# A change to a kernel

A Trainium2 kernel in raw Bass. Each change is traced through the code before it is run; then its result is given, and at the end why.

## The inputs

From the reference program:

~~~python
kernel_name = 'mk_adj_preln_d2_adj_r2_5f3689'
~~~

The reference program's inputs, by name, type and shape:

~~~text
x: float32 [4096, 128]
adj: float32 [4096, 4096]
L0_gnn_weight: float32 [128, 128]
L0_gnn_bias: float32 [128]
L1_gnn_context: float32 [4096, 256]
L1_gnn_W_common: float32 [128, 256]
L1_gnn_w_left: float32 [128]
L1_gnn_b_left: float32 []
L1_gnn_w_right: float32 [128]
L1_gnn_b_right: float32 []
~~~

## The kernel

This version passes the check below. Parts that the changes do not touch are left out, as marked.

~~~python
import math
from contextlib import ExitStack
import concourse.bass as bass
from concourse import mybir
F32 = mybir.dt.float32
F16 = mybir.dt.float16
BF16 = mybir.dt.bfloat16
I8 = mybir.dt.int8
ALU = mybir.AluOpType
ACT = mybir.ActivationFunctionType
AX_X = mybir.AxisListType.X
RMAX = bass.bass_isa.ReduceOp.max
P = 128
Q = 32
NQ = P // Q
L = 4
CH = L * P
XSLOTS = 4
HB = 2
HALVES = L // HB
TSLOTS = 4
XT_AHEAD = 4
BESIDE = 8
LOW, HIGH = range(NQ // 2), range(NQ // 2, NQ)
MIN_NORM2 = 1e-30
MAX_NORM = 1.0 - 1e-5
ARTANH_RIM = 6.103033822758835
ARTANH_CLIP = 1.0 - 1e-7
LN_EPS = 1e-5
SLOPE = 0.2
SCALE = 4096.0
class Steps:
    def __init__(self, eng, sem, base=0):
        self.eng, self.sem, self.base, self.n = eng, sem, base, 0
    def __call__(self, ins):
        self.n += 1
        ins.then_inc(self.sem, 1)
        self.eng.wait_ge(self.sem, self.base + self.n)
def bass_two_graph_layers(nc, x, adj, weight, bias, context, w_common, w_left, b_left, w_right, b_right, out):
    N, D = x.shape
    C = context.shape[1]
    NK = N // P
    NC = N // CH
    TH = NC * HALVES
    GW = 2 * D + 2
    assert D == P and NC % 2 == 0 and NC >= 4 and w_common.shape == (P, C)
    with ExitStack() as ctx:
        def sb(name, shape, dt):
            return ctx.enter_context(nc.sbuf_tensor(name, shape, dt))
        def sem(name):
            return ctx.enter_context(nc.semaphore(name))
        mask = sb("mask", [P, NC, NK, CH], I8)
        h2_room = sb("h2_room", [P, NK * D * 4], I8)
        XT_BYTES = NK * D * 4
        phase_1_bytes = XT_BYTES + XSLOTS * CH * L * 4 + TSLOTS * CH * 4
        phase_2_bytes = 2 * NK * GW * 2 + 3 * 2 * L * CH * 2
        room = sb("room", [P, max(phase_1_bytes, phase_2_bytes) + CH * 4], I8)
# ... lines 58 to 69 left out
        def view(tensor, offset, shape, dt):
            size = {F32: 4, F16: 2, BF16: 2}[dt]
            n = 1
            for s in shape:
                n *= s
            v = tensor[:, offset:offset + n * size].bitcast(dt)
            if len(shape) == 2:
                v = v.rearrange("p (a b) -> p a b", a=shape[0])
            if len(shape) == 3:
                v = v.rearrange("p (a b c) -> p a b c", a=shape[0], b=shape[1])
            return v
        o = 0
        xt = view(room, o, [NK, D], F32)
        o += NK * D * 4
        loaded = view(room, o, [XSLOTS, L * NQ, L * Q], F32)
        o += XSLOTS * CH * L * 4
        turned = view(room, o, [TSLOTS, CH], F32)
        o = room.shape[1] - CH * 4
        support_T = view(room, o, [CH], F32)
        half_slot = L * CH * 2
        nl_at = XT_BYTES
        assert nl_at == 4 * half_slot and (NC - XSLOTS) % XSLOTS == 0
        nl_even = view(room, nl_at, [CH], F32)
        o = nl_at + CH * 4
        G = [None, None]
# ... lines 95 to 113 left out
        def tmp(shape):
            n = 4
            for d in shape:
                n *= d
            place[0] -= n
            assert place[0] >= NK * CH
            return view(scratch, place[0], shape, F32)
# ... lines 121 to 129 left out
        ps = ctx.enter_context(nc.psum_tensor("ps", [P, 8, 512], F32))
# ... lines 131 to 135 left out
        nl_dram = nc.dram_tensor("neg_left", (NK, P), F32, kind="Internal").ap()
        weights_in, context_weights_in = sem("weights_in"), sem("context_weights_in")
        x_in_sem, cx_in = [sem(f"x_loaded_{l}") for l in range(L)], [sem(f"context_loaded_{l}") for l in range(L)]
        zeroed, ident_made, powers_made = sem("ident_zeroed"), sem("ident_made"), sem("powers_made")
        adj_in = [sem(f"adj_loaded_{s}") for s in range(XSLOTS)]
        block_turned, block_multiplied, half_signed = sem("block_turned"), sem("block_multiplied"), sem("half_signed")
        dve_step, pool_step, weight_heads, weights_summed = (sem("dve_step"), sem("pool_step"), sem("weight_heads"),
                                                            sem("weights_summed"))
# ... lines 144 to 152 left out
        tangent_scales, fb_ready, xt_ready = sem("tangent_scales"), sem("fb_ready"), sem("xt_ready")
# ... lines 154 to 173 left out
        def nodes(t):
            return t.rearrange("(s b l q) d -> s b q l d", b=NQ, l=L, q=Q)
        x_n, out_n = nodes(x), nodes(out)
        x_l, cx_l = (t.rearrange("(s b l q) d -> l b q s d", b=NQ, l=L, q=Q) for t in (x, context))
        adj_n = adj.rearrange("(s r p) (g b j) -> s g b p r j", r=CH // Q, p=Q, b=NQ, j=L * Q)
        def pick(view_, c):
            if isinstance(c, int):
                return view_[c]
            v = view_[bass.ds(c, 1)]
            names = "abdefg"[:len(v.shape) - 1]
            return v.rearrange(f"z {' '.join(names)} -> (z {names[0]}) {' '.join(names[1:])}")
        def chunked(eng, chunk):
            chunk(0, 0)
            chunk(1, 1)
            with eng.Fori(1, NC // 2) as pair:
                chunk(pair * 2, 0)
                chunk(pair * 2 + 1, 1)
        def cols(t, start, n):
            return t[:, start:start + n] if isinstance(start, int) else t[:, bass.ds(start, n)]
        def nl_count(c, parity):
            if isinstance(c, int):
                return 16 * (c // 2 + 1)
            return c * 8 + (8 if parity else 16)
        def slot(c, g):
            return g % 3 if isinstance(c, int) and c == 0 else (3, 4, 0, 1)[g % 4]
        def compared_by_dve(c, g):
            return L if isinstance(c, int) and c == 0 and g == 0 else HB
        def by_l(t, l, j=None):
            v = t.rearrange("p (s l) d -> p l s d", l=L)[:, l]
            return v if j is None else v[:, j * L:(j + 1) * L]
        def cols_l(t, l, j=None):
            v = t.rearrange("p (s l) -> p l s", l=L)[:, l]
            return v if j is None else v[:, j * L:(j + 1) * L]
        groups = [(u // 2, u % 2, [L * s + u // 2 for s in range(L * (u % 2), L * (u % 2) + L)])
                  for u in range(NK // L)]
        NG = len(groups)
# ... lines 210 to 212 left out
        def _(sp):
            def load_nodes(t, src, into, blocks):
                for l in range(L):
                    for b in blocks:
                        sp.dma_start(by_l(t, l)[b * Q:(b + 1) * Q], src[l, b]).then_inc(into[l], 16)
            load_nodes(x_in, x_l, x_in_sem, LOW)
            def store_x1(p):
                sp.wait_ge(x1_ready, p + 1)
                os = pick(out_n, p)
                for b in range(NQ):
                    sp.dma_start(os[b], xk[b * Q:(b + 1) * Q]).then_inc(x1_stored, 16)
            def load_x(p):
                if not (isinstance(p, int) and p == 0):
                    sp.wait_ge(x1_stored, p * (16 * NQ))
                    sp.wait_ge(h2_ready, p)
                xs = pick(x_n, p)
                for b in range(NQ):
                    sp.dma_start(xk[b * Q:(b + 1) * Q], xs[b]).then_inc(xk_loaded, 16)
            def load(c, _):
                rows = pick(adj_n, c)
                for g in range(NC):
                    if not (isinstance(c, int) and c == 0 and g < XSLOTS):
                        sp.wait_ge(block_turned, c * NK + L * (g - XSLOTS + 1))
                    for b in LOW:
                        sp.dma_start(loaded[b * Q:(b + 1) * Q, g % XSLOTS], rows[g, b]).then_inc(
                            adj_in[g % XSLOTS], 16)
                    if isinstance(c, int) and c == 0 and g == XSLOTS - 1:
                        load_nodes(cx, cx_l, cx_in, range(NQ))
                    if g == 1 and not (isinstance(c, int) and c < 2):
                        store_x1(c - 2)
                    if g == 3 and not (isinstance(c, int) and c < 1):
                        load_x(c - 1)
            def neg_left_row(c, parity):
                sp.dma_start(nl[parity], (nl_dram[c * L:(c + 1) * L] if isinstance(c, int) else
                                          nl_dram[bass.ds(c * L, L)]).rearrange("(a l) p -> a (l p)", a=1)
                             .broadcast_to([P, CH])).then_inc(nl_loaded[parity], 16)
            chunked(sp, load)
            sp.wait_ge(nl_stored, 16)
            sp.wait_ge(block_turned, NC * NK - (XSLOTS - 1) * L)
            neg_left_row(0, 0)
            store_x1(NC - 2)
            load_x(NC - 1)
            def rows_out(p):
                os = pick(out_n, p)
                for b in range(NQ):
                    sp.dma_start(x1k[b * Q:(b + 1) * Q], os[b]).then_inc(x1_loaded, 16)
                sp.wait_ge(y_ready, p + 1)
                for b in range(NQ):
                    sp.dma_start(os[b], y[b * Q:(b + 1) * Q]).then_inc(out_stored, 16)
            def chunk_of_phase_2(c, parity):
                sp.wait_ge(parts_ready, c * NC - NC)
                neg_left_row(c, parity)
                rows_out(c - 2)
            store_x1(NC - 1)
            neg_left_row(1, 1)
            sp.wait_ge(x1_stored, NC * 16 * NQ)
            sp.wait_ge(rest_ready, NK)
            sp.wait_ge(rest0_ready, NC)
# ... lines 271 to 273 left out
            rows_out(NC - 2)
            for b in range(NQ):
                sp.dma_start(x1k[b * Q:(b + 1) * Q], out_n[NC - 1, b]).then_inc(x1_loaded, 16)
            for l in range(0, L, 2):
                sp.wait_ge(y_ready, NC + l // 2)
                for b in range(NQ):
                    sp.dma_start(out_n[NC - 1, b][:, l:l + 2], y[b * Q:(b + 1) * Q, l:l + 2]).then_inc(out_stored, 16)
            sp.wait_ge(out_stored, (NC + 1) * 16 * NQ)
        @block.gpsimd
        def _(pool):
# ... lines 284 to 299 left out
            def power(dst, src, exponent):
                n = src.shape[1]
                return nc.gpsimd.tensor_tensor(dst, src, exponent.broadcast_to([P, n]), ALU.pow)
            def square_h(u):
                l, j, ks = groups[u]
                pool.wait_ge(h_ready, L * (u + 1))
                nc.gpsimd.tensor_tensor(by_l(x_in, l, j), by_l(h, l, j), by_l(h, l, j), ALU.mult).then_inc(h_squared, 1)
            for l in range(L):
# ... lines 308 to 313 left out
                if 0 < l < L - 1:
                    square_h(l - 1)
            for u in range(NG + 1):
                if L - 2 <= u < NG:
                    square_h(u)
                if u >= 2 and u % 2 == 0:
# ... lines 320 to 327 left out
            def left_or_right(w, part):
                ks = slice(part * BESIDE, (part + 1) * BESIDE)
                if w == 0 and part == 0:
                    pool.wait_ge(v_copied, 1)
                    pool.wait_ge(roots_asked, 1)
                    for l in range(L):
                        pool.wait_ge(cx_in[l], 16 * NQ)
                side(nc.gpsimd.tensor_tensor(products, cx[:, ks, :],
                                             v_rows[:, w, :].unsqueeze(1).broadcast_to([P, BESIDE, C]), ALU.mult))
# ... lines 337 to 341 left out
            def sums_and_rows():
                side(tt(r_col[:], lr[:, 1, :], wlr[:, 3:4].broadcast_to([P, NK]), ALU.add))
                side(tt(lr[:, 0, :], lr[:, 0, :], wlr[:, 2:3].broadcast_to([P, NK]), ALU.add))
                side(tt(neg_l, constants[:, 2:3].broadcast_to([P, NK]), lr[:, 0, :], ALU.subtract))
                pool.dma_start(nl_dram.rearrange("k p -> p k"), neg_l, allow_slow_non_contiguous=True).then_inc(
                    nl_stored, 16)
            def largest():
                for k in range(1, NK):
                    so_far = r_col[:, 0:1] if k == 1 else extreme[:, k % 2:k % 2 + 1]
                    side(nc.gpsimd.tensor_scalar(extreme[:, 1 - k % 2:2 - k % 2], r_col[:, k:k + 1], so_far, None,
                                                 ALU.max))
                nc.gpsimd.partition_all_reduce(extreme[:, 2:3], extreme[:, NK % 2:NK % 2 + 1], P, RMAX).then_inc(
                    rmax_all, 1)
                pool.wait_ge(rmax_all, 1)
            def exponents():
                R = extreme[:, 2:3].broadcast_to([P, NK])
                pool.wait_ge(nl_stored, 16)
                side(tt(a_col, lr[:, 0, :], R, ALU.add))
                side(tt(s1_col, r_col[:], R, ALU.subtract))
                side(tt(b_col, a_col, constants[:, 0:1].broadcast_to([P, NK]), ALU.mult))
                side(tt(s0_col, s1_col, constants[:, 0:1].broadcast_to([P, NK]), ALU.mult))
                nc.gpsimd.tensor_scalar(lr[:, 0, :], a_col, 0.0, None, ALU.max)
                side(nc.gpsimd.tensor_scalar(extreme, a_col, 0.0, SLOPE, ALU.min, ALU.mult))
                side(tt(lr[:, 0, :], lr[:, 0, :], extreme, ALU.add))
                side(tt(a_col, a_col, lr[:, 0, :], ALU.subtract))
                side(tt(b_col, b_col, lr[:, 0, :], ALU.subtract))
            def exponentials(n):
                two = factors[:, 2 * n:2 * n + 2, :].rearrange("p a k -> p (a k)")
                side(nc.gpsimd.tensor_tensor(two, euler[:].broadcast_to([P, 2 * NK]), two, ALU.pow))
                if n == 1:
                    nc.gpsimd.tensor_tensor(two, two, constants[:, 1:2].broadcast_to([P, 2 * NK]), ALU.mult).then_inc(
                        factors_ready, 1)
# ... lines 374 to 376 left out
            def beside(n=1):
                for _ in range(n):
                    if parts:
                        f, args = parts.pop(0)
                        f(*args)
            pool.wait_ge(xt_ready, NK)
            beside()
            def norms(p):
                pool.wait_ge(sums_ready, p + 1)
                nc.gpsimd.tensor_tensor(post[:, 8:16], post[:, 0:8], powers[:], ALU.pow).then_inc(norms_ready, 1)
            def inverse_std(p):
                pool.wait_ge(var_ready, p + 1)
                nc.gpsimd.tensor_tensor(post[:, 48:52], post[:, 40:44], powers[:, 0:L], ALU.pow).then_inc(std_ready, 1)
# ... lines 390 to 414 left out
            def last_steps(c, parity):
                step = Steps(pool, pool_step, c)
                pool.wait_ge(recip_ready, c + 1)
                if not (isinstance(c, int) and c == 0):
                    pool.wait_ge(out_stored, c * (16 * NQ))
                step(nc.gpsimd.tensor_tensor(y, summed[:, :, 0:D], summed[:, :, D:2 * D], ALU.add))
                ins = nc.gpsimd.tensor_tensor(y, y, post[:, 52:52 + L].unsqueeze(2).broadcast_to([P, L, D]), ALU.mult)
                ins.then_inc(summed_read, 1)
                pool.wait_ge(y_relu, c + 1)
                pool.wait_ge(x1_loaded, c * (16 * NQ) + 16 * NQ)
                nc.gpsimd.tensor_tensor(y, y, x1k, ALU.add).then_inc(y_ready, 1)
            last_steps(0, 0)
# ... lines 427 to 432 left out
        def _(pe):
# ... lines 434 to 437 left out
            pe.matmul(ps_W[:, P:P + 1], W_in, hb_colv, start=True, stop=True).then_inc(small_turned, 1)
            for u in range(NG + 1):
                if u < NG:
                    pe.wait_ge(h_ready, L * (u + 1))
                    if u >= 2:
# ... lines 443 to 461 left out
            def turn_support(p):
                pe.wait_ge(support_copied, p + 1)
                if not (isinstance(p, int) and p == 0):
                    pe.wait_ge(relu_ready, p)
                    pe.wait_ge(u_squared, p)
                for l in range(L):
                    mm = pe.transpose(support[:, l, :], support_T[:, l * P:(l + 1) * P], ident[:])
                mm.then_inc(support_turned, 1)
            def product(c, parity):
                number = isinstance(c, int)
                if not number or c >= 2:
                    pe.wait_ge(support_copied, c - 1)
                for k in range(NK):
                    pe.wait_ge(block_turned, c * NK + k + 1)
                    if number and c == 0:
                        pe.wait_ge(xt_ready, k + 1)
                    pe.matmul(acc[parity], xt[:, k, :], turned[:, k % TSLOTS, :],
                              start=(k == 0), stop=(k == NK - 1)).then_inc(block_multiplied, 1)
                    if k == 2 and not (number and c == 0):
                        turn_support(c - 1)
            chunked(pe, product)
            turn_support(NC - 1)
            def attend(c, parity):
                number = isinstance(c, int)
                for g in range(NC):
                    pe.wait_ge(parts_ready, c * NC + g + 1)
                    for t in range(L):
                        if g == 0 and not (number and c == 0):
                            pe.wait_ge(rows_taken, c * L + t - L + 1)
                        if g == 0 and number and c == 0:
                            if t == 0:
                                pe.wait_ge(weight_cols, 1)
                            if t == 2:
                                pe.wait_ge(sums_ready, NC)
                        for kk in range(L):
                            k = g * L + kk
                            if number and c == 0 and t == 0:
                                pe.wait_ge(rest_ready, k + 1)
                                pe.wait_ge(rest0_ready, g + 1)
# ... lines 501 to 509 left out
        def _(act):
# ... lines 511 to 513 left out
            def load_high(rows, g):
                for b in HIGH:
                    act.dma_start(loaded[b * Q:(b + 1) * Q, g % XSLOTS], rows[g, b]).then_inc(adj_in[g % XSLOTS], 16)
            for l in range(L):
                for b in HIGH:
                    act.dma_start(by_l(x_in, l)[b * Q:(b + 1) * Q], x_l[l, b]).then_inc(x_in_sem[l], 16)
            for g in range(XSLOTS):
                load_high(adj_n[0], g)
            def copy_hT(u):
                act.wait_ge(hT_turned, u + 1)
                if u >= 2:
                    act.wait_ge(mx_done, u - 1)
                nc.scalar.activation(hT[:, u % 2, :], ps_hT[u % 2], ACT.Copy).then_inc(hT_copied, 1)
            def copy_mx(u):
                l, j, ks = groups[u]
                act.wait_ge(mx_done, u + 1)
                nc.scalar.activation(by_l(mx, l, j).rearrange("p (n a) d -> p n a d", a=2), ps_mx[u % 2],
                                     ACT.Copy).then_inc(mx_copied, 1)
            for u, (l, j, ks) in enumerate(groups):
                act.wait_ge(affine_ready, l + 1)
                for k in ks:
                    nc.scalar.activation(h[:, k, :], x_in[:, k, :], ACT.Relu, bias=sv[:, 3, k:k + 1],
                                         scale=sv[:, 2, k:k + 1]).then_inc(h_ready, 1)
                if u == 0:
                    act.wait_ge(bias_powers, 1)
                    nc.scalar.activation(post[:, 2:3], post[:, 1:2], ACT.Tanh).then_inc(bias_tanh, 1)
                if u == 1:
                    act.wait_ge(small_turned, 2)
                    nc.scalar.activation(WT, ps_W, ACT.Copy).then_inc(wt_copied, 1)
                if u >= 1:
                    copy_hT(u - 1)
                if u >= 2:
                    copy_mx(u - 2)
            copy_hT(NG - 1)
            copy_mx(NG - 2)
            copy_mx(NG - 1)
            act.wait_ge(powers_made, 1)
            for n, (asked, count, fn, row, rows, done) in enumerate((
                    (roots_asked, 1, ACT.Sqrt, 5, 2, roots_done), (act_asked, 1, ACT.Ln, 8, 2, act_done),
                    (act_asked, 2, ACT.Tanh, 11, 1, act_done), (roots_asked, 2, ACT.Sqrt, 5, 1, roots_done),
                    (act_asked, 3, ACT.Ln, 8, 2, act_done))):
                nc.scalar.activation(table_cells[:, n:n + 1], powers[:, L:L + 1], fn)
                act.wait_ge(asked, count)
                nc.scalar.activation(sv[:, row:row + rows, :], sv[:, row:row + rows, :], fn).then_inc(done, 1)
                if n == 0:
                    act.wait_ge(v_made, 1)
                    nc.scalar.activation(v_rows.rearrange("p a b -> p (a b)"), ps_v, ACT.Copy).then_inc(v_copied, 1)
            def bias_part(k):
                if k >= XT_AHEAD:
                    act.wait_ge(xt_ready, k - XT_AHEAD + 1)
                nc.scalar.activation(fb[:, k % XT_AHEAD, :], hb, ACT.Copy, scale=sv[:, 14, k:k + 1]).then_inc(
                    fb_ready, 1)
            act.wait_ge(tangent_scales, 1)
            for k in range(XT_AHEAD):
                bias_part(k)
            def post_steps(p):
                row = p * L
                def copy():
                    act.wait_ge(block_multiplied, p * NK + NK)
                    if not (isinstance(p, int) and p == 0):
                        act.wait_ge(support_turned, p)
                    nc.scalar.activation(support_T[:], acc_of[0], ACT.Copy).then_inc(support_copied, 1)
                def squares():
                    act.wait_ge(relu_ready, p + 1)
                    nc.scalar.activation(sq1, support, ACT.Square).then_inc(u_squared, 1)
                    nc.scalar.activation(sq2, relu_u[:], ACT.Square).then_inc(relu_squared, 1)
                def tanh():
                    act.wait_ge(shrunk_ready, p + 1)
                    nc.scalar.activation(post[:, 28:32], post[:, 24:28], ACT.Tanh).then_inc(tanh_ready, 1)
                def normed():
                    act.wait_ge(norm2_ready, p + 1)
                    if isinstance(p, int) and p == NC - 1:
                        act.wait_ge(rest0_ready, 1)
                    for l in range(L):
                        dst = (h2[:, row + l, :] if isinstance(p, int) else
                               h2[:, bass.ds(row + l, 1), :].rearrange("p o d -> p (o d)"))
                        ins = nc.scalar.activation(dst, xk[:, l, :], ACT.Relu, bias=post[:, 36 + l:37 + l],
                                                   scale=post[:, 48 + l:49 + l])
                    ins.then_inc(h2_ready, 1)
                return {0: copy, 4: squares, 8: tanh, 15: normed}
            acc_of = [None]
            def signs(c, parity):
                number = isinstance(c, int)
                acc_of[0] = acc[1 - parity]
                steps = {} if number and c == 0 else post_steps(c - 1)
                mc = mask[:, c] if number else mask[:, bass.ds(c, 1)].rearrange("p o k i -> p (o k) i")
                rows = pick(adj_n, c)
                further = None if number and c == NC - 1 else adj_n[c + 1] if number else pick(adj_n, c + 1)
                for half in range(TH):
                    act.wait_ge(block_turned, c * NK + HB * (half + 1))
                    slots = half % HALVES * HB
                    nc.scalar.activation(mc[:, half * HB:(half + 1) * HB, :], turned[:, slots:slots + HB, :],
                                         ACT.Sign).then_inc(half_signed, 1)
                    if number and c == 0:
                        for k in range(XT_AHEAD + half * HB, min(NK, XT_AHEAD + (half + 1) * HB)):
                            bias_part(k)
                    if half in steps:
                        steps[half]()
                    if half % HALVES == HALVES - 1:
                        tile = half // HALVES + XSLOTS
                        if tile < NC:
                            load_high(rows, tile)
                        elif further is not None:
                            load_high(further, tile - NC)
            for c in range(NC):
                signs(c, c % 2)
            acc_of[0] = acc[1]
            last = post_steps(NC - 1)
            last[0]()
            act.wait_ge(half_signed, NC * TH)
            def heads(g):
                act.wait_ge(h2_ready, g + 1)
                for k in range(g * L, g * L + L):
                    nc.scalar.activation(G[1][:, k, 0:D], h2[:, k, :], ACT.Copy,
                                         scale=s1_col[:, k:k + 1]).then_inc(head_ready, 1)
            def edges(c, parity):
                number = isinstance(c, int)
                mc = mask[:, c] if number else mask[:, bass.ds(c, 1)].rearrange("p o k i -> p (o k) i")
                for g in range(NC):
                    if number and c == 0 and g:
                        heads(g)
                    if number and c == 0:
                        if g >= 3:
                            act.wait_ge(parts_used, g - 2)
                    elif number and c == 1 and g < 2:
                        act.wait_ge(edges_ready, NC)
                    elif g == 3:
                        act.wait_ge(rows_summed, c * L)
                    else:
                        act.wait_ge(parts_used, c * (NC - 1) + g - 3 if g > 3 else
                                    c * (NC - 1) - (NC - 1) + g + 5)
                    nc.scalar.activation(neg[slot(c, g)], mc[:, g * L:(g + 1) * L, :], ACT.Relu,
                                         scale=4.0).then_inc(edges_ready, 1)
                    if g == (1 if number else 2) and not (number and c == 0):
                        scale_rows(c - 1)
                    if g == 0:
                        act.wait_ge(nl_loaded[parity], nl_count(c, parity))
                    ins = None
                    for kk in range(compared_by_dve(c, g), L):
                        k = g * L + kk
                        ins = nc.scalar.activation(pos[slot(c, g)][:, kk, :], nl[parity], ACT.Sign, scale=-1.0,
                                                   bias=r_col[:, k:k + 1])
                    if ins is not None:
                        ins.then_inc(signs_ready, 1)
                    if number and c == 0 and g == 0:
                        heads(g)
                        last[4]()
                    if number and c == 0 and g in (2, 6):
                        last[8 if g == 2 else 15]()
                    if g == NC // 2 and not (number and c == 0):
                        relu_rows(c - 1)
            def relu_rows(p):
                act.wait_ge(summed_read, p + 1)
                nc.scalar.activation(y, y, ACT.Relu).then_inc(y_relu, 1)
            def scale_rows(p):
                for t in range(L):
                    act.wait_ge(rows_summed, p * L + t + 1)
                    if not (isinstance(p, int) and p == 0 and t < 2):
                        act.wait_ge(rows_taken, p * L + t - 1)
                    nc.scalar.activation(neg_part[:, t % 2, :], ps[:, 2 * t, 0:GW], ACT.Copy,
                                         scale=cols(b_col, p * L + t, 1)).then_inc(neg_scaled, 1)
            chunked(act, edges)
            scale_rows(NC - 1)
        @block.vector
        def _(dve):
            v = nc.vector
            step = Steps(dve, dve_step)
            def affine0(l):
                dve.wait_ge(rstd0_ready, l + 1)
                v.scalar_tensor_tensor(out=cols_l(sv[:, 3, :], l), in0=by_l(mv0, l)[:, :, 0], scalar=-1.0,
                                       in1=cols_l(sv[:, 2, :], l), op0=ALU.mult, op1=ALU.mult).then_inc(
                    affine_ready, 1)
            for l in range(L):
                dve.wait_ge(x_in_sem[l], 16 * NQ)
                ks = range(l, NK, L)
                for k in ks:
                    ins = v.bn_stats(stats0[:, k, :], x_in[:, k, :])
                if l >= 1:
                    affine0(l - 1)
                step(ins)
                for k in ks:
                    ins = v.bn_aggr(mv0[:, k, :], stats0[:, k, :])
                step(ins)
                v.tensor_scalar(cols_l(sv[:, 0, :], l), by_l(mv0, l)[:, :, 1], LN_EPS, None, ALU.add).then_inc(
                    var0_ready, 1)
                if l == 1:
                    dve.wait_ge(bias_tanh, 1)
                    step(v.scalar_tensor_tensor(out=post[:, 4:5], in0=post[:, 2:3], scalar=MAX_NORM,
                                                in1=post[:, 3:4], op0=ALU.min, op1=ALU.mult))
                    v.tensor_scalar(hb_colv, b_colv, post[:, 4:5], None, ALU.mult).then_inc(bias_ready, 1)
                if l == 0:
                    dve.wait_ge(weights_in, 16 * 3)
                    step(v.tensor_tensor(b_sq, bias_b, bias_b, ALU.mult))
                    step(v.reduce_sum(post[:, 0:1], b_sq, AX_X))
                    v.tensor_scalar(post[:, 0:1], post[:, 0:1], MIN_NORM2, None, ALU.max).then_inc(bias_summed, 1)
            affine0(L - 1)
            step(v.tensor_scalar(hb, bias_b, post[:, 4:5], None, ALU.mult))
            step(v.tensor_tensor(b_sq, hb, hb, ALU.mult))
            step(v.reduce_sum(post[:, 5:6], b_sq, AX_X))
            b2 = post[:, 5:6]
            def turn_block(c, k):
                g, l = k // L, k % L
                if l == 0:
                    dve.wait_ge(adj_in[g % XSLOTS], c * (16 * NQ * NC // XSLOTS) + 16 * NQ * (g // XSLOTS + 1))
                if not (isinstance(c, int) and c == 0 and k < TSLOTS):
                    dve.wait_ge(block_multiplied, c * NK + k - TSLOTS + 1)
                    if k % HB == 0:
                        dve.wait_ge(half_signed, c * TH + (k - TSLOTS) // HB + 1)
                v.transpose(
                    turned[:, k % TSLOTS, :].rearrange("p (l b i) -> p b l i", l=L, b=NQ),
                    loaded[:, g % XSLOTS, :, l * Q:(l + 1) * Q].rearrange("p (b l) q -> p b l q", b=NQ)).then_inc(
                    block_turned, 1)
            for u in range(NG + 2):
                if u < NG:
                    l, j, ks = groups[u]
                    dve.wait_ge(h_squared, u + 1)
                    v.reduce_sum(cols_l(sv[:, 5, :], l, j), by_l(x_in, l, j), AX_X)
                if NG - TSLOTS <= u < NG:
                    turn_block(0, u - (NG - TSLOTS))
                if u >= 2:
                    l, j, ks = groups[u - 2]
                    if u % 2 == 0:
                        dve.wait_ge(mx_squared, u // 2)
                    else:
                        dve.wait_ge(mx_copied, u - 1)
                        dve.wait_ge(h_squared, u - 1)
                        got = by_l(mx, l, j)[:, :, 0:D]
                        step(v.tensor_tensor(by_l(h, l, j), got, got, ALU.mult))
                    ins = v.reduce_sum(cols_l(sv[:, 6, :], l, j), by_l(h, l, j), AX_X)
            step(ins)
            HN, MN, P1, X2, T1, T2 = (sv[:, n, :] for n in (5, 6, 10, 12, 13, 14))
            MB = mx[:, :, D]
            def artanh_over(n, inv, dst, cap, asked):
                lo, hi = sv[:, 8, :], sv[:, 9, :]
                p, q, s, m = sv[:, 15, :], sv[:, 20, :], sv[:, 21, :], sv[:, 22, :]
                step(v.tensor_scalar(p, n, cap, None, ALU.min))
                v.tensor_scalar(lo, p, 1.0, None, ALU.add)
                v.tensor_scalar(hi, p, -1.0, 1.0, ALU.mult, ALU.add).then_inc(act_asked, 1)
                step(v.tensor_tensor(q, p, p, ALU.mult))
                step(v.tensor_scalar(s, q, 1.0 / 13, None, ALU.mult))
                for c in (1 / 11, 1 / 9, 1 / 7, 1 / 5, 1 / 3):
                    step(v.scalar_tensor_tensor(out=s, in0=s, scalar=c, in1=q, op0=ALU.add, op1=ALU.mult))
                v.tensor_scalar(m, p, 0.3, None, ALU.is_lt)
                step(v.scalar_tensor_tensor(out=s, in0=s, scalar=1.0, in1=p, op0=ALU.add, op1=ALU.mult))
                dve.wait_ge(act_done, asked)
                step(v.tensor_tensor(lo, lo, hi, ALU.subtract))
                step(v.scalar_tensor_tensor(out=s, in0=lo, scalar=-0.5, in1=s, op0=ALU.mult, op1=ALU.add))
                step(v.tensor_tensor(s, s, m, ALU.mult))
                step(v.scalar_tensor_tensor(out=lo, in0=lo, scalar=0.5, in1=s, op0=ALU.mult, op1=ALU.add))
                step(v.tensor_tensor(dst, lo, inv, ALU.mult))
            v.tensor_scalar(sv[:, 5:7, :], sv[:, 5:7, :], MIN_NORM2, None, ALU.max).then_inc(roots_asked, 1)
            dve.wait_ge(roots_done, 1)
            step(v.reciprocal(sv[:, 24:26, :], sv[:, 5:7, :]))
            artanh_over(HN, sv[:, 24, :], T1, ARTANH_CLIP, 1)
            v.tensor_tensor(sv[:, 11, :], T1, MN, ALU.mult).then_inc(act_asked, 1)
            dve.wait_ge(act_done, 2)
            step(v.tensor_scalar(P1, sv[:, 11, :], MAX_NORM, None, ALU.min))
            step(v.tensor_tensor(X2, P1, P1, ALU.mult))
            step(v.tensor_tensor(P1, P1, sv[:, 25, :], ALU.mult))
            XY = sv[:, 16, :]
            step(v.tensor_tensor(XY, P1, MB, ALU.mult))
            step(v.tensor_scalar(XY, XY, 2.0, 1.0, ALU.mult, ALU.add))
            A, B, DEN = sv[:, 17, :], sv[:, 18, :], sv[:, 19, :]
            v.tensor_scalar(A, XY, b2, None, ALU.add)
            v.tensor_scalar(B, X2, -1.0, 1.0, ALU.mult, ALU.add)
            step(v.scalar_tensor_tensor(out=DEN, in0=X2, scalar=b2, in1=XY, op0=ALU.mult, op1=ALU.add))
            step(v.tensor_scalar(DEN, DEN, 1e-15, None, ALU.max))
            step(v.reciprocal(DEN, DEN))
            v.tensor_tensor(B, B, DEN, ALU.mult)
            step(v.tensor_tensor(A, A, P1, ALU.mult))
            step(v.tensor_tensor(A, A, DEN, ALU.mult))
            step(v.tensor_tensor(T1, MN, A, ALU.mult))
            step(v.tensor_tensor(T1, T1, T1, ALU.mult))
            step(v.tensor_tensor(T2, A, B, ALU.mult))
            step(v.tensor_tensor(T2, T2, MB, ALU.mult))
            step(v.scalar_tensor_tensor(out=T1, in0=T2, scalar=2.0, in1=T1, op0=ALU.mult, op1=ALU.add))
            step(v.tensor_tensor(T2, B, B, ALU.mult))
            step(v.scalar_tensor_tensor(out=HN, in0=T2, scalar=b2, in1=T1, op0=ALU.mult, op1=ALU.add))
            v.tensor_scalar(HN, HN, MIN_NORM2, None, ALU.max).then_inc(roots_asked, 1)
            dve.wait_ge(roots_done, 2)
            step(v.reciprocal(sv[:, 24, :], HN))
            artanh_over(HN, sv[:, 24, :], T1, MAX_NORM, 3)
            v.tensor_tensor(T2, B, T1, ALU.mult)
            v.tensor_tensor(T1, A, T1, ALU.mult).then_inc(tangent_scales, 1)
            dve.wait_ge(tangent_scales, 1)
            def tangent(k):
                dve.wait_ge(fb_ready, k + 1)
                v.scalar_tensor_tensor(out=xt[:, k, :], in0=mx[:, k, 0:D], scalar=T1[:, k:k + 1],
                                       in1=fb[:, k % XT_AHEAD, :], op0=ALU.mult, op1=ALU.add).then_inc(xt_ready, 1)
            POST = 6
            def post_steps(p):
                first = isinstance(p, int) and p == 0
                chain = Steps(dve, dve_step, p * POST + step.n)
                UI, RN, INV, F, VN, TH_, TF, CO = (post[:, a:b] for a, b in (
                    (8, 12), (12, 16), (16, 20), (20, 24), (24, 28), (28, 32), (32, 36), (56, 60)))
                def relu():
                    dve.wait_ge(support_turned, p + 1)
                    v.tensor_scalar(relu_u[:], support, 0.0, None, ALU.max).then_inc(relu_ready, 1)
                def sums_u():
                    dve.wait_ge(u_squared, p + 1)
                    v.reduce_sum(post[:, 0:4], sq1, AX_X)
                def sums_relu():
                    dve.wait_ge(relu_squared, p + 1)
                    chain(v.reduce_sum(post[:, 4:8], sq2, AX_X))
                    v.tensor_scalar(post[:, 0:8], post[:, 0:8], MIN_NORM2, None, ALU.max).then_inc(sums_ready, 1)
                def shrink():
                    dve.wait_ge(norms_ready, p + 1)
                    chain(v.tensor_scalar(F, UI, ARTANH_RIM, 1.0, ALU.mult, ALU.min))
                    v.tensor_tensor(VN, F, RN, ALU.mult).then_inc(shrunk_ready, 1)
                def coefficient():
                    dve.wait_ge(tanh_ready, p + 1)
                    v.reciprocal(INV, VN)
                    chain(v.scalar_tensor_tensor(out=TF, in0=TH_, scalar=MAX_NORM, in1=F, op0=ALU.min, op1=ALU.mult))
                    chain(v.tensor_tensor(CO, TF, INV, ALU.mult))
                def residual(ls):
                    if ls[0] == 0:
                        dve.wait_ge(xk_loaded, p * (16 * NQ) + 16 * NQ)
                    for l in ls:
                        ins = v.scalar_tensor_tensor(out=xk[:, l, :], in0=relu_u[:, l, :], scalar=CO[:, l:l + 1],
                                                     in1=xk[:, l, :], op0=ALU.mult, op1=ALU.add)
                    if ls[-1] == L - 1:
                        ins.then_inc(x1_ready, 1)
                def spread(ls):
                    if ls[0] == 0:
                        dve.wait_ge(x1_ready, p + 1)
                    for l in ls:
                        ins = v.bn_stats(stats[:, l, :], xk[:, l, :])
                    if ls[-1] == L - 1:
                        chain(ins)
                def variance():
                    v.memset(post[:, 61:62], 0.0)
                    for l in range(L):
                        ins = v.bn_aggr(mv[:, l, :], stats[:, l, :])
                    chain(ins)
                    v.tensor_scalar(post[:, 40:44], mv[:, :, 1], LN_EPS, None, ALU.add).then_inc(var_ready, 1)
                def affine():
                    dve.wait_ge(std_ready, p + 1)
                    if not first:
                        dve.wait_ge(h2_ready, p)
                    v.scalar_tensor_tensor(out=post[:, 36:40], in0=mv[:, :, 0], scalar=-1.0, in1=post[:, 48:52],
                                           op0=ALU.mult, op1=ALU.mult).then_inc(norm2_ready, 1)
                return {7: relu, 12: sums_u, 13: sums_relu, 17: shrink, 20: coefficient,
                        21: lambda: residual((0, 1)), 22: lambda: residual((2, 3)), 23: lambda: spread((0, 1)),
                        24: lambda: spread((2, 3)), 25: variance, 29: affine}
            def turn(c, parity):
                number = isinstance(c, int)
                steps = {} if number and c == 0 else post_steps(c - 1)
                for k in range(NK):
                    if not (number and c == 0 and k < TSLOTS):
                        turn_block(c, k)
                    if number and c == 0:
                        tangent(k)
                    if k in steps:
                        steps[k]()
            chunked(dve, turn)
            last = [f for _, f in sorted(post_steps(NC - 1).items())]
            def compare(c, parity, g):
                if isinstance(c, int) and c == 0 and g == 0:
                    dve.wait_ge(block_multiplied, (NC - 1) * NK + NK // 2)
                    dve.wait_ge(nl_loaded[0], 16)
                else:
                    dve.wait_ge(edges_ready, c * NC + g + 1)
                for kk in range(compared_by_dve(c, g)):
                    k = g * L + kk
                    ins = v.tensor_scalar(pos[slot(c, g)][:, kk, :], nl[parity], r_col[:, k:k + 1], -1.0,
                                          ALU.is_le, ALU.add)
                ins.then_inc(compared, 1)
            compare(0, 0, 0)
            dve.wait_ge(block_multiplied, NC * NK)
            dve.wait_ge(half_signed, NC * TH)
            dve.wait_ge(factors_ready, 1)
            for w, s_col in ((0, s0_col), (1, s1_col)):
                ins = v.tensor_copy(G[w][:, :, 2 * D], s_col[:])
            ins.then_inc(weight_heads, 1)
            dve.wait_ge(weight_heads, 1)
            for w, s_col in ((0, s0_col), (1, s1_col)):
                ins = v.tensor_tensor(G[w][:, :, 2 * D + 1], s_col[:], G[w][:, :, 2 * D], ALU.subtract)
            ins.then_inc(weight_cols, 1)
            last.pop(0)()
            def rests(g, part):
                first = g * L + part * HB if g else 0
                for k in range(first, g * L + (part + 1) * HB) if g or part else ():
                    dve.wait_ge(head_ready, k + 1)
                    v.scalar_tensor_tensor(out=G[1][:, k, D:2 * D], in0=h2[:, k, :], scalar=s1_col[:, k:k + 1],
                                           in1=G[1][:, k, 0:D], op0=ALU.mult, op1=ALU.subtract).then_inc(
                        rest_ready, 1)
            def split(c, parity):
                number = isinstance(c, int)
                if not (number and c == 0):
                    dve.wait_ge(nl_loaded[parity], nl_count(c, parity))
                ahead = not (number and c == 0)
                if ahead:
                    compare(c, parity, 0)
                for g in range(NC):
                    pos_g, neg_g = pos[slot(c, g)], neg[slot(c, g)]
                    if not ahead and g:
                        compare(c, parity, g)
                    if not ahead:
                        rests(g, 0)
                    dve.wait_ge(edges_ready, c * NC + g + 1)
                    if ahead or g:
                        dve.wait_ge(signs_ready, c * NC + g)
                    dve.wait_ge(compared, c * NC + g + 1)
                    v.tensor_tensor(pos_g, pos_g, neg_g, ALU.add).then_inc(coded, 1)
                    if not ahead:
                        rests(g, 1)
                    rows_at = 0 if number and c == 1 else 1
                    if ahead and g + 1 < NC and not rows_at <= g <= 1:
                        compare(c, parity, g + 1)
                    dve.wait_ge(coded, c * NC + g + 1)
                    v.tensor_scalar(neg_g, pos_g, 3.0, None, ALU.is_equal)
                    v.tensor_scalar(pos_g, pos_g, 4.0, None, ALU.is_ge).then_inc(parts_ready, 1)
                    if not ahead:
                        for _ in range({0: 2, 1: 1, 2: 3, 3: 3, 4: 1}.get(g, 0)):
                            last.pop(0)()
                    if g == rows_at and ahead:
                        take_rows(c - 1)
                    if ahead and g <= 1 and g >= rows_at:
                        compare(c, parity, g + 1)
            def take(p, t):
                if t == 0 and not (isinstance(p, int) and p == 0):
                    dve.wait_ge(summed_read, p)
                dve.wait_ge(neg_scaled, p * L + t + 1)
                v.scalar_tensor_tensor(out=summed[:, t, :], in0=ps[:, 2 * t + 1, 0:GW],
                                       scalar=cols(a_col, p * L + t, 1), in1=neg_part[:, t % 2, :],
                                       op0=ALU.mult, op1=ALU.add).then_inc(rows_taken, 1)
            def take_rows(p):
                for t in range(L):
                    take(p, t)
                dve.wait_ge(rows_taken, p * L + L)
                v.tensor_tensor(post[:, 56:60], summed[:, :, 2 * D], summed[:, :, 2 * D + 1], ALU.add).then_inc(
                    weights_summed, 1)
                dve.wait_ge(weights_summed, p + 1)
                v.reciprocal(post[:, 52:56], post[:, 56:60]).then_inc(recip_ready, 1)
            chunked(dve, split)
            final = Steps(dve, final_step)
            for l in range(0, L, 2):
                take(NC - 1, l)
                take(NC - 1, l + 1)
                if l == 0:
                    dve.wait_ge(out_stored, (NC - 1) * (16 * NQ))
                two = slice(l, l + 2)
                dve.wait_ge(rows_taken, (NC - 1) * L + l + 2)
                v.tensor_tensor(post[:, 56 + l:58 + l], summed[:, two, 2 * D], summed[:, two, 2 * D + 1], ALU.add)
                final(v.tensor_tensor(y[:, two], summed[:, two, 0:D], summed[:, two, D:2 * D], ALU.add))
                final(v.reciprocal(post[:, 52 + l:54 + l], post[:, 56 + l:58 + l]))
                for n in (l, l + 1):
                    ins = v.tensor_scalar(y[:, n], y[:, n], post[:, 52 + n:53 + n], 0.0, ALU.mult, ALU.max)
                final(ins)
                dve.wait_ge(x1_loaded, NC * (16 * NQ))
                v.tensor_tensor(y[:, two], y[:, two], x1k[:, two], ALU.add).then_inc(y_ready, 1)
_INS = ['x', 'adj', 'L0_gnn_weight', 'L0_gnn_bias', 'L1_gnn_context', 'L1_gnn_W_common', 'L1_gnn_w_left',
        'L1_gnn_b_left', 'L1_gnn_w_right', 'L1_gnn_b_right']
_OUTS = [((4096, 128), 'float32')]
def kernel(**inputs):
    import numpy as _np
    import concourse.bacc as _bacc
    from concourse import mybir as _mybir
    from concourse.bass_utils import run_bass_kernel_spmd as _run
    nc = _bacc.Bacc("TRN2", target_bir_lowering=False, num_devices=1)
    arrays, args = {}, []
    for name in _INS:
        a = _np.ascontiguousarray(inputs[name])
        if a.ndim == 0 or name.endswith(("b_left", "b_right")):
            a = a.reshape(1, 1)
        arrays[f"in_{name}_dram"] = a
        args.append(nc.dram_tensor(f"in_{name}_dram", a.shape, _mybir.dt.from_np(a.dtype), kind="ExternalInput").ap())
    for i, (shape, dtype) in enumerate(_OUTS):
        dt = _mybir.dt.from_np(_np.dtype(dtype))
        args.append(nc.dram_tensor(f"out_{i}_dram", shape, dt, kind="ExternalOutput").ap())
    bass_two_graph_layers(nc, *args)
    r = _run(nc, [arrays], core_ids=[0])
    return r.results[0]["out_0_dram"]
~~~

## The check

Each version is built for the chip and then run in the instruction-level simulator with its race detector on. The run must end, and the outputs must be finite and agree with the reference within bounds. A version can fail by a data race, a semaphore race, a deadlock, NaN or inf, wrong values, a read of memory that it has not written, or a refusal by the build. The simulator fills memory that was never written with NaN and refuses most reads of bytes that still belong to an earlier tile. The race detector takes semaphore waits and drains, with what follows from them, as order. Queue order serves between TensorE's matmuls and transposes, except in the row-tile case below; on another engine it does not order a compute instruction's write after an earlier compute instruction's read, whatever the distance. It also counts as data races, when nothing orders them, two engines on one PSUM bank and 32-partition quadrant, reads included; two matmuls from different row tiles of one tiling mode into one bank and quadrant; and two Pool instructions in which different Q7 cores both read or both write the same 16 partitions, the cores being counted from each operand's start partition. A wait on an engine's compute instruction covers its earlier compute instructions. Most reads of SBUF or PSUM bytes last written under another tensor's name are refused, padding included.

## Change 1, to the kernel above

~~~diff
--- before.py
+++ after.py
@@ -719,9 +719,10 @@
                     dve.wait_ge(block_multiplied, c * NK + k - TSLOTS + 1)
                     if k % HB == 0:
                         dve.wait_ge(half_signed, c * TH + (k - TSLOTS) // HB + 1)
-                v.transpose(
-                    turned[:, k % TSLOTS, :].rearrange("p (l b i) -> p b l i", l=L, b=NQ),
-                    loaded[:, g % XSLOTS, :, l * Q:(l + 1) * Q].rearrange("p (b l) q -> p b l q", b=NQ)).then_inc(
+                if k % 2 == 0:
+                    v.transpose(
+                    turned[:, k % TSLOTS:k%TSLOTS+2, :].rearrange("p k (l b i) -> p k b l i", l=L, b=NQ),
+                    loaded[:, g % XSLOTS, :, l * Q:(l + 2) * Q].rearrange("p (b l) (k q) -> p k b l q", b=NQ, k=2)).then_inc(
                     block_turned, 1)
             for u in range(NG + 2):
                 if u < NG:
~~~

### Trace

1. The diff has one hunk, in `turn_block`.
   - The call `v.transpose(...).then_inc(block_turned, 1)` moves under `if k % 2 == 0`.
   - The output becomes `turned[:, k % TSLOTS:k%TSLOTS+2, :]`, two slots, viewed `p k b l i`.
   - The input becomes columns `l * Q:(l + 2) * Q` of `loaded[:, g % XSLOTS]`, viewed `p k b l q`.
   - The waits above it on `adj_in`, `block_multiplied` and `half_signed` are unchanged. Semaphore `block_turned` is touched through its number of increments.

2. Shapes and bounds. N is 4096, so NK = 32, NC = 8, NG = 8, TH = 16.
   - For even k the slot is 0 or 2, so the slice is 0:2 or 2:4, inside TSLOTS = 4. l is 0 or 2, so the input columns are 0:64 or 64:128, inside L*Q = 128.
   - Both views are [128, 2, 4, 4, 32]. Output steps are 512, 32, 128, 1; input steps are 32, 512, 128, 1.
   - Each 32-element run is still one block of one tile, and k picks tile l or l+1, so the values would land where the two old calls put them.

3. Is the operand legal? Dim 0 steps one partition row, and four free dims follow. The Trainium skill (SBUF page) describes an operand as one start address with step/num pairs in a 4-D tensor layout, with the partition count held separately. Four free dims fit that description. It does not give a limit specific to the transpose, so nothing printed shows a refusal.

4. Are the input bytes loaded? At l = 0 the line `dve.wait_ge(adj_in[g % XSLOTS], ...)` waits for 64 on the first use: two DMAs from SP over `LOW` and two from ACT over `HIGH`, each adding 16. That covers all four l columns of the slot, so the wider read is covered.

5. First trips by increments. At u = 4..7 the calls `turn_block(0, 0)` to `turn_block(0, 3)` run without the reuse waits. Only k = 0 and k = 2 issue a transpose, so `block_turned` reaches 2 where it used to reach 4. Slots 0 to 3 hold data all the same.

6. `turn(0, 0)`, k = 0..3: only `tangent(k)` runs. It waits `fb_ready >= k + 1`, and ACT's `bias_part(0..3)` meets that before `signs`. `xt_ready` reaches 4.

7. k = 4: DVE waits `block_multiplied >= 1` and `half_signed >= (4 - 4)//2 + 1 = 1`.
   - PE matmul 0 waits `block_turned >= 1` and `xt_ready >= 1`; both hold.
   - ACT half 0 waits `block_turned >= HB * 1 = 2`; it holds.
   - The transpose writes slots 0 and 1, and `block_turned` becomes 3.

8. Does anything protect slot 1 here? Matmul 1 reads `turned[:, 1, :]`. The wait of 1 covers matmul 0 alone, and the `half_signed` wait covers ACT's read of slots 0:2 but not PE's. Nothing printed orders matmul 1's read before this write. It is an unordered pair, a possible data race.

9. k = 5: the `block_multiplied` wait still runs, for 2. Matmul 1 needs `block_turned >= 2`, which holds. There is no transpose. `tangent(5)` needs `fb_ready >= 6`; ACT's half 0 issues `bias_part(4)` and `bias_part(5)`, whose `xt_ready` waits of 1 and 2 hold.

10. k = 6: DVE waits `block_multiplied >= 3`. Matmul 2 needs `block_turned >= 3`, met by k = 4. Next is `half_signed >= (6 - 4)//2 + 1 = 2`.
    - The second increment comes from ACT half 1, behind `act.wait_ge(block_turned, c * NK + HB * (half + 1))` with value 4.
    - `block_turned` is 3, and the fourth increment belongs to the k = 6 transpose, which stands behind this wait.
    - DVE waits for ACT and ACT waits for DVE. No other printed line increments `block_turned`.

11. Could another route release it? PE is at matmul 3, waiting `block_turned >= 4`, so it is stuck on the same count. SP waits on larger counts (`L * (g - XSLOTS + 1)` is 4 at g = 4) and increments neither semaphore. The cycle is closed in chunk 0, so middle and last trips are never reached. Had it gone on, a chunk would give 16 increments against the 32 that `c * NK` counts.

12. Weighing. The halved `block_turned` count stops DVE and ACT at k = 6 on every schedule, whatever the timing. The unordered write to slot 1 at k = 4 comes slightly earlier and may be reported instead, depending on how the detector reports. The certain stop ranks above it: the forecast is a hang, with a data race as the main alternative.

Verdict before the run: it deadlocks (chance of passing: 2 in 100).

### Result

The version failed with a data race.

~~~text
RaceCondition: Single-core race (core 0)
WRITE(room) without proper synchronization with prior op READ(room) which is PE instruction #70, but this WRITE is only synchronized with PE instructions through #69.
Prior Instruction I-1123 :  PE Matmult wait:S[xt_ready]>=2 out=[dt.float32@ps_set:[[4096, 128], [1, 512]]] in=[dt.float32@room_set+12800:[[14912, 128], [1, 512]], dt.float32@room_set+128:[[14912, 128], [1, 128]]] start_tensor_calc=False stop_tensor_calc=False tile_size=(128, 128) tile_position=(0, 0)  update:S[block_multiplied]++1
Current Instruction I-4096 : DVE StreamTranspose wait:S[half_signed]>=1 out=[dt.float32@room_set+12288:[[14912, 128], [512, 2], [32, 4], [128, 4], [1, 32]]] in=[dt.float32@room_set+6144:[[14912, 128], [32, 2], [128, 16], [1, 32]]]  update:S[block_turned]++1
~~~

## Trying a fix

Step 8 found this race: I-4096 is the k = 4 transpose, overwriting slot 1 while I-1123, matmul 1, reads it (PE #70, synchronized through #69). The wait must cover k + 1's old tile. Step 10's lost increments need mending too: each paired transpose must count 2, preserving every reader's `c * NK` arithmetic.

~~~diff
--- before.py
+++ after.py
@@ -717,5 +717,5 @@
                     dve.wait_ge(adj_in[g % XSLOTS], c * (16 * NQ * NC // XSLOTS) + 16 * NQ * (g // XSLOTS + 1))
                 if not (isinstance(c, int) and c == 0 and k < TSLOTS):
-                    dve.wait_ge(block_multiplied, c * NK + k - TSLOTS + 1)
+                    dve.wait_ge(block_multiplied, c * NK + k - TSLOTS + 2)
                     if k % HB == 0:
                         dve.wait_ge(half_signed, c * TH + (k - TSLOTS) // HB + 1)
@@ -724,5 +724,5 @@
                     turned[:, k % TSLOTS:k%TSLOTS+2, :].rearrange("p k (l b i) -> p k b l i", l=L, b=NQ),
                     loaded[:, g % XSLOTS, :, l * Q:(l + 2) * Q].rearrange("p (b l) (k q) -> p k b l q", b=NQ, k=2)).then_inc(
-                    block_turned, 1)
+                    block_turned, 2)
             for u in range(NG + 2):
                 if u < NG:
~~~

At k = 4 the wait becomes 2, so both overwritten slots are free of PE reads; at k = 6 `block_turned` is already 6, so ACT half 1 can pass its wait for 4. In chunk 0 the earlier multiply waits need tiles and tangents already issued. The main risk is the build refusing a compute increment of 2, since the Trainium skill's overview gives 1 for compute semaphores. Wrong values from the five-dim transpose are a smaller risk. Chance of passing: 66 in 100.

The patched version passed the check.

The run passed. It confirms that the wait and the increment together suffice; no run tested either hunk alone, and the patched version was not run on a chip. The patch cures the race. The build took the compute increment of 2 that the forecast doubted. The raised wait also runs in odd-k calls, which issue no transpose, so it adds a little order there. Moving the `block_multiplied` wait under `if k % 2 == 0` should avoid that; the `half_signed` wait already runs only at even k, since HB is 2. The paired transpose is kept.

## Why change 1 failed

Deciding rule, from the check and the message: a compute instruction's write must be ordered after every earlier read of its bytes, on each other engine that reads them, by semaphore waits or drains or by what follows from them.

In the kernel before the change, slot 1 was written by the k = 5 call, after a wait for 2. The paired write moved that slot's overwrite to k = 4 and kept the wait of a single slot; `half_signed` orders ACT's read, not PE's.

A chip could read wrong values here: the Trainium skill's architecture page calls unsynchronised concurrent access to the same memory a real hazard, and no semaphore holds the transpose behind matmul 1. By the code the hang at k = 6 would follow (not run).

The trace in hindsight. Step 8 reached the real cause, with the right slot, matmul and wait. It went wrong in calling it "a possible data race", and step 12 compounded this: "The certain stop ranks above it".

That assumed the race depends on timing. The printed rule says the detector takes semaphore waits as order, and no wait orders this pair on any schedule. The k = 4 transpose is also issued before the k = 6 wait that closes the cycle, and matmul 1's waits, `block_turned >= 2` and `xt_ready >= 2`, are already satisfiable by then. So the race is met first.

The hang is sound by its counts as a second fault, though no run shows it alone. The patched version does not have it, since each transpose adds 2.

To carry over. When one write is widened over several ring slots, check that its reuse wait covers the last slot's reader on each engine. Where the earlier read can already issue, a missing wait before a write is met ahead of a deadlock that only a later trip closes.
